# A change to a kernel

A Trainium2 kernel in raw Bass. Each change is traced through the code before it is run; then its result is given, and at the end why.

## The inputs

The reference program's inputs, by name, type and shape:

~~~text
L0_attn_x: float32 [8, 256, 128]
L0_attn_W_qkv: float32 [128, 384]
L0_attn_b_qkv: float32 [384]
L0_attn_A_qkv: float32 [128, 8]
L0_attn_B_qkv: float32 [8, 384]
L0_attn_W_proj: float32 [128, 128]
L0_attn_b_proj: float32 [128]
L0_attn_A_proj: float32 [128, 8]
L0_attn_B_proj: float32 [8, 128]
L0_ffn_weight_fp8: float32 [128, 128]
L0_ffn_bias: float32 [128]
L0_ffn_input_scale: float32 [1]
L0_ffn_weight_scale: float32 [1]
L1_attn_W_in: float32 [128, 512]
L1_attn_conv_w: float32 [256, 1, 4]
L1_attn_conv_b: float32 [256]
L1_attn_W_xproj: float32 [256, 33]
L1_attn_w_dt: float32 [256]
L1_attn_b_dt: float32 [256]
L1_attn_A_log: float32 [256, 16]
L1_attn_D_param: float32 [256]
L1_attn_W_out: float32 [256, 128]
L1_ffn_router_w: float32 [8, 128]
L1_ffn_w1: float32 [8, 128, 512]
L1_ffn_b1: float32 [8, 512]
L1_ffn_w2: float32 [8, 512, 128]
L1_ffn_b2: float32 [8, 128]
~~~

## The kernel

This version passes the check below. Parts that the changes do not touch are left out, as marked.

~~~python
from contextlib import ExitStack
import concourse.bass as bass
from concourse import mybir
F32 = mybir.dt.float32
BF16 = mybir.dt.bfloat16
I32 = mybir.dt.int32
U32 = mybir.dt.uint32
ALU = mybir.AluOpType
ACT = mybir.ActivationFunctionType
AX = mybir.AxisListType.X
P = 128
EPS = 1e-5
HEADS, HD = 16, 8
PAIRS = HEADS // 2
T = 512
TT = T // P
SEQ = 256
NB = T // SEQ
# ... lines 19 to 25 left out
EXPERTS = 8
# ... lines 27 to 33 left out
LAG_V = LAG + 2
SLOTS_A = 10
SLOTS_F = 10
SPLIT = JOBS - 4
SLOTS_S = 9
T_SILU = 31
TAIL = 38
STEPS_B = 12
CONSTS = 8
CFRONT, CSPLIT, CCOMMIT, CBACK = 17, 17, 1, 19
STACK = len(QPARTS) * HD
class Chain:
    def __init__(self, eng, sem, stage, per):
        self.eng, self.sem, self.base, self.per, self.n = eng, sem, stage * per, per, 0
    def link(self, ins):
        self.n += 1
        ins.then_inc(self.sem, 1)
        self.eng.wait_ge(self.sem, self.base + self.n)
# ... lines 52 to 58 stand in the diff
    CAP = -(-3 * N // (2 * EXPERTS))
    SLOTS = EXPERTS * CAP
    ST = CAP // P
    assert CAP % P == 0
    with ExitStack() as ctx:
        def sb(name, shape, dt=F32):
            return ctx.enter_context(nc.sbuf_tensor(name, shape, dt))
        def psum(name, shape=(P, 512), dt=F32):
            return ctx.enter_context(nc.psum_tensor(name, list(shape), dt))
        def sem(name):
            return ctx.enter_context(nc.semaphore(name))
# ... lines 70 to 86 left out
        wout = sb("wout", [P, DB, P])
        rwT = sb("rwT", [P, EXPERTS])
        bqs = sb("bqs", [P, 1])
        aneg = sb("aneg", [P, DB, STATES])
        key8 = sb("key8", [P, TT, EXPERTS])
        key8i = sb("key8i", [P, TT, EXPERTS], I32)
        dump = sb("dump", [P, TT])
# ... lines 94 to 100 stand in the diff
            a = cols[:, NCOL:NCOL + n]
            NCOL += n
            return a
        bqc, bkc = col(1), col(1)
        convw = col(DB * TAPS)
# ... lines 106 to 111 left out
        xT = sb("xT", [P, T])
        qparts = sb("qparts", [P, 2, 3, T], BF16)
        qs = sb("qs", [P, NB, PAIRS, SEQ], BF16)
        ks = sb("ks", [P, PAIRS, T], BF16)
# ... lines 116 to 119 left out
        qf = sb("qf", [P, 2, T])
        oq = sb("oq", [P, 4, T])
# ... lines 122 to 124 left out
        oT = sb("oT", [P, T])
        x1 = sb("x1", [P, TT, P])
        x2n = sb("x2n", [P, TT, P])
        norms = [[sb(f"{what}{n}", [P, TT] + rest) for what, rest in
                  (("st6", [6]), ("mv", [2]), ("vpe", []), ("negmean", []), ("rstd", []), ("shift", []))]
                 for n in range(2)]
        pre = sb("pre", [P, DB, T])
        qc, qm = pre[:, 0, :], pre[:, 1, :]
        x2T = sb("x2T", [P, T])
        xq = x2T[:]
        xpad = sb("xpad", [P, DB, NB, SEQ + TAPS - 1])
        cacc = sb("cacc", [P, DB, T])
        xn = sb("xn", [P, DB, T])
        szn = sb("szn", [P, DB, T])
        bcf = sb("bcf", [2 * STATES, T])
        x2 = sb("x2", [P, TT, P])
        xc = sb("xc", [P, DB, T])
        sz = sb("sz", [P, DB, T])
        dlt = sb("dlt", [P, DB, T])
        dx = sb("dx", [P, DB, T])
        brep = [sb(f"brep{n}", [P, NC, T]) for n in range(2)]
        crep = [sb(f"crep{n}", [P, NC, T]) for n in range(2)]
# ... lines 147 to 153 stand in the diff
        lg = sb("lg", [P, TT, EXPERTS])
        lge = sb("lge", [P, TT, EXPERTS])
# ... lines 156 to 167 stand in the diff
        b1c = sb("b1c", [P, EXPERTS, FB])
        yall = brep[0][:].rearrange("p n t -> p (n t)").rearrange("p (t c) -> p t c", c=P)
        E = [psum("E0"), psum("E1")]
        M = [psum("M0"), psum("M1")]
        V = psum("V")
        GF = psum("GF")
# ... lines 174 to 176 left out
        zeroed = sem("zeroed")
        consts = sem("consts")
# ... lines 179 to 194 left out
        varb_ready, rstdb_ready = sem("varb_ready"), sem("rstdb_ready")
        powf, powb = sem("powf"), sem("powb")
# ... lines 197 to 207 left out
        b_pe, b_act, b_dve = sem("b_pe"), sem("b_act"), sem("b_dve")
        BPE, BACT, BDVE = 4, 4, 4
        scattered = sem("scattered")
        c_att, c_front, c_back = sem("c_att"), sem("c_front"), sem("c_back")
        c_commit = sem("c_commit")
        b1_in = sem("b1_in")
        passed = sem("passed")
# ... lines 215 to 221 stand in the diff
        out_done = sem("out_done")
        block = ctx.enter_context(nc.Block())
        LOADS_A, LOADS = 5, 9
        PREP_DVE = 17
        def wait(eng, signal, count):
            if not isinstance(count, int) or count > 0:
                eng.wait_ge(signal, count)
        def wait_apart(eng, signal, count):
            wait(eng, signal, count)
            eng.sem_inc(passed, 1)
        def is_first(g):
            return isinstance(g, int) and g == 0
        def stages(eng, phase, between):
# ... lines 235 to 242 left out
            with eng.Fori(1, GROUPS - 2) as g:
# ... lines 244 to 246 left out
            phase(1, GROUPS - 1, GROUPS - 2, GROUPS - 3)
            between(None, GROUPS - 3, GROUPS - 2)
            phase(0, None, GROUPS - 1, GROUPS - 2)
            phase(1, None, GROUPS - 1, GROUPS - 2)
            between(None, GROUPS - 2, GROUPS - 1)
            phase(0, None, None, GROUPS - 1)
            phase(1, None, None, GROUPS - 1)
            between(None, GROUPS - 1, None)
# ... lines 255 to 263 left out
        def down_count(e):
            return 1 + EPE * e + FB + (2 if e + 1 < EXPERTS else 1)
        @block.sync
        def _(sp):
            def load(signal, *pairs):
                for dst, src in pairs:
                    sp.dma_start(dst, src).then_inc(signal, 16)
            load(wa_in, (wqkv[:], wqkv_in), (aq[:], aqkvT_in[:, 0:P]), (bq[:], aqkvT_in[:, P:]), (cols[:], cols_in),
                 (rows[:], rows_in.partition_broadcast(P)))
            def load_rest():
                load(w_in, (wproj[:], wproj_in), (ap_[:], aprojT_in[:, 0:P]), (bp[:], aprojT_in[:, P:]),
                     (wf[:], wfp8T_in), (scales[:], scales_in.partition_broadcast(P)), (win[:], win_in),
# ... lines 276 to 283 stand in the diff
                if c >= 2 and which == 0:
                    wait_apart(sp, u_ready, 3 * (8 * s_ + 2 * (c - 1)))
                if c >= 2 and which == 1:
                    wait_apart(sp, h_ready, 2 * (8 * s_ + 2 * (c - 1)))
                sp.dma_start(dst[:], bcd[bass.ds(s_, 1), row:row + NC, :].rearrange("o n t -> o (n t)")
                                 .to_broadcast([P, NC * T]).rearrange("p (n t) -> p n t", n=NC)).then_inc(signal, 16)
            def load_x(a):
                wait_apart(sp, qkv_mm, 3 * a)
                sp.dma_start(xT[:], xT_in_d[:, bass.ds(a * T, T)]).then_inc(xT_in, 16)
            def store_part(a, r):
                if r < 2:
                    sp.wait_ge(q_read, 4 * a + 3 + r)
                else:
                    sp.wait_ge(parts_ready, a + 1)
                for n, order in enumerate((QPARTS, KPARTS)):
                    for m, part in enumerate(order):
                        if part == r:
                            sp.dma_start(parts[n][:, m], qparts[:, n, r, :]).then_inc(parts_out, 16)
            def load_stacks(a):
                wait_apart(sp, parts_out, 16 * 2 * len(QPARTS) * (a + 1))
                wait_apart(sp, qk_mm, 32 * a)
                if is_first(a):
                    sp.wait_ge(prep_dve, 5)
                for i in range(2):
                    q_rows, k_rows = (parts[n].rearrange("(j i) n d t -> i (n d) j t", i=2)[i] for n in range(2))
                    for b in range(NB):
                        sp.dma_start(qs[64 * i:64 * i + STACK, b], q_rows[:, :, b * SEQ:(b + 1) * SEQ]
                                     ).then_inc(stack_in[i], 16)
                    sp.dma_start(ks[64 * i:64 * i + STACK], k_rows).then_inc(stack_in[i], 16)
            def between(a, g, f):
# ... lines 314 to 318 left out
                if f is not None:
                    wait_apart(sp, bc_out, 16 * (f + 1))
                    wait_apart(sp, h_ready, 2 * 8 * f)
# ... lines 322 to 328 left out
            def phase(part, a, f, s_, nxt=None):
                if f is not None and part == 0:
                    wait_apart(sp, committed, f)
                    sp.dma_start(xtok[:], x_in_d[bass.ds(f * T, T), :].rearrange("(t p) c -> p t c", p=P)
# ... lines 333 to 335 left out
                for t, k, n in subslots(part, a, f, s_):
                    if n == 3 and a is not None and k < 8:
                        q = k
                        b, j = q // 4, 2 * (q % 4)
                        sp.wait_ge(mrow_ready, 8 * a + q + 1)
                        for i in range(2):
                            dst = qs[64 * i + STACK:64 * i + STACK + 1, b, j:j + 2, :]
                            sp.dma_start(dst.rearrange("o j (a t) -> o (j a) t", a=2),
# ... lines 344 to 350 left out
                if f is not None and part == 1:
                    sp.wait_ge(f_act, FACT * f + 10)
                    sp.dma_start(bcd[bass.ds(f, 1), :, :].rearrange("o n t -> (o n) t"), bcf[:]).then_inc(bc_out, 16)
                if nxt is not None:
                    store_part(nxt, 2)
            stages(sp, phase, between)
            sp.wait_ge(y_mm, 8 * GROUPS)
            for e in range(EXPERTS):
# ... lines 359 to 364 stand in the diff
                    sp.wait_ge(e_dve, e - 1)
                sp.dma_start(w1s[w], w1_in[e]).then_inc(we_in[w], 16)
                sp.dma_start(w2s[w], w2_in[e].rearrange("(f p) d -> p f d", p=P)).then_inc(we_in[w], 16)
                sp.dma_start(b2s[w], b2_in[e].partition_broadcast(P)).then_inc(we_in[w], 16)
                if e == 1:
                    sp.wait_ge(scattered, 16 * TILES)
# ... lines 371 to 376 stand in the diff
                             x3all[:, g * TT:(g + 1) * TT, :]).then_inc(out_done, 16)
            sp.wait_ge(out_done, 16 * GROUPS)
        @block.tensor
        def _(pe):
# ... lines 381 to 383 left out
            def turn(dst, src, n=TT):
                for t in range(n):
                    last = pe.transpose(dst[:, t * P:(t + 1) * P], src[:, t, :], ident[:])
                return last
            def attend_qk(a):
                pe.wait_ge(xT_in, 16 * (a + 1))
                wait(pe, max_read, 32 * a - 1)
                pe.matmul(M[0][:], wqkv[:, 0:P], xT[:], start=True, stop=True).then_inc(qkv_mm, 1)
                wait(pe, max_read, 32 * a)
                pe.matmul(M[1][:], wqkv[:, P:2 * P], xT[:], start=True, stop=True).then_inc(qkv_mm, 1)
# ... lines 394 to 399 left out
            def max_head(a, q, n):
# ... lines 401 to 407 left out
                for t in range(2):
                    last = pe.matmul(M[n % 2][:, t * SEQ:(t + 1) * SEQ],
# ... lines 410 to 447 left out
            def front(g, t):
                F, A, D = FPE * g, FACT * g, FDVE * g
                if t < 4:
# ... lines 451 to 455 left out
                    turn(GF, oq[:, :, t * P:(t + 1) * P]).then_inc(f_pe, 1)
                if t == 5:
                    pe.wait_ge(f_dve, D + 4)
                    turn(GF, otok).then_inc(f_pe, 1)
                if t == 7:
                    pe.wait_ge(f_act, A + 1)
                    pe.wait_ge(f_pool, FPOOL * g + 1)
                    product_and_rest(GF, oT, wproj, xtok).then_inc(f_pe, 1)
                if t == 11:
                    pe.wait_ge(f_act, A + 2)
                    turn(GF, x1).then_inc(f_pe, 1)
                if t == 15:
                    pe.wait_ge(f_dve, D + 5)
                    pe.wait_ge(f_pool, FPOOL * g + 2)
                    product_and_rest(GF, xq, wf, xtok).then_inc(f_pe, 1)
                if t == 19:
                    pe.wait_ge(f_act, A + 3)
                    turn(GF, x2n).then_inc(f_pe, 1)
                if t in (21, 23, 25, 27):
                    n = (t - 21) // 2
                    pe.wait_ge(f_act, A + 4 + n)
                    pe.matmul(GF[:], win[:, n * P:(n + 1) * P], x2T[:], start=True, stop=True
                              ).then_inc(f_pe, 1)
                if t == T_SILU + 1:
                    pe.wait_ge(f_act, A + 9)
                    for eb in range(DB):
                        last = pe.matmul(GF[0:32, :], wx[:, eb, 1:33], xn[:, eb, :], start=(eb == 0), stop=(eb == 1))
                    last.then_inc(f_pe, 1)
                if t in (T_SILU + 2, T_SILU + 4):
                    db = (t - T_SILU - 2) // 2
                    pe.wait_ge(f_act, A + 10 + db)
                    for eb in range(DB):
                        last = pe.matmul(GF[:], wd[:, eb, db * P:(db + 1) * P], xn[:, eb, :],
                                         start=(eb == 0), stop=(eb == 1))
                    last.then_inc(f_pe, 1)
            def product_and_rest(dst, xT_, w, rest):
                for m in range(TT):
                    pe.matmul(dst[:, m * P:(m + 1) * P], xT_[:, m * P:(m + 1) * P], w[:], start=True, stop=False)
                    last = pe.matmul(dst[:, m * P:(m + 1) * P], ident[:], rest[:, m, :], start=False, stop=True)
                return last
            def back(g, t, W):
                if t == 0:
                    pe.wait_ge(b_dve, BDVE * g + 1)
                    for m in range(TT):
                        for db in range(DB):
                            pe.matmul(W[:, m * P:(m + 1) * P], yg[:, db, m * P:(m + 1) * P], wout[:, db, :],
                                      start=(db == 0), stop=False)
                        last = pe.matmul(W[:, m * P:(m + 1) * P], ident[:], x2[:, m, :], start=False, stop=True)
# ... lines 504 to 510 stand in the diff
                        last = pe.matmul(W[:, m * 8:(m + 1) * 8], x3T[:, m * P:(m + 1) * P], rwT[:],
                                         start=True, stop=True)
                    last.then_inc(b_pe, 1)
                if t == 8:
                    pe.wait_ge(b_dve, BDVE * g + 3)
                    counts = W[:, 0:TT * EXPERTS].rearrange("p (t e) -> p t e", t=TT)
                    pe.matmul(counts, tri[:], oh[:], start=True, stop=False, skip_group_check=True)
                    for v in range(TT - 1):
                        pe.matmul(counts[:, v + 1:], ones[:], oh[:, v:v + 1, :].to_broadcast([P, TT - 1 - v, EXPERTS]),
                                  start=False, stop=(v == TT - 2), skip_group_check=True)
                    for m in range(TT):
                        last = pe.matmul(W[:, 32:40], ones[:], oh[:, m, :], start=(m == 0), stop=(m == TT - 1))
                    last.then_inc(b_pe, 1)
            def phase(part, a, f, s_, nxt=None):
                for t, k, n in subslots(part, a, f, s_):
# ... lines 526 to 539 left out
                    if back_of(s_) is not None:
                        back(back_of(s_), t, Y[1] if a is not None else M[1])
                    if nxt is not None and t == JOBS:
                        attend_qk(nxt)
            def between(a, g, f):
# ... lines 545 to 548 left out
                if is_first(a):
                    pe.wait_ge(w_in, 16 * LOADS)
                    pe.matmul(GF[:, 0:P], ap_[:], bp[:], start=True, stop=True).then_inc(prep_pe, 1)
                    pe.wait_ge(consts, CONSTS)
                    pe.wait_ge(prep_dve, PREP_DVE)
                if g is not None and f is None:
                    for t in range(STEPS_B):
                        back(g, t, M[1])
            stages(pe, phase, between)
            def e_turn(e):
# ... lines 559 to 565 stand in the diff
                w = e % 2
                pe.wait_ge(we_in[w], 48 * (e // 2 + 1))
                pe.wait_ge(e_act, EACT * e + 1)
                for f, bank in enumerate((E[0], E[1], M[0], V)):
                    if e >= 1:
                        pe.wait_ge(e_act, EACT * (e - 1) + 2 + f)
                    pe.matmul(bank[:, 0:CAP], w1s[w][:, f * P:(f + 1) * P], xeT[w], start=True, stop=True
                              ).then_inc(e_pe, 1)
                if e + 1 < EXPERTS:
                    e_turn(e + 1)
                pe.wait_ge(e_act, EACT * e + 1 + FB)
                if e >= 2:
                    pe.wait_ge(e_dve, e - 1)
                for t in range(ST):
# ... lines 580 to 582 left out
                last.then_inc(e_pe, 1)
        @block.scalar
        def _(act):
            act.dma_start(b1c[:], b1c_in).then_inc(b1_in, 16)
            act.wait_ge(wa_in, 16 * LOADS_A)
            act.activation(aneg[:].rearrange("p b n -> p (b n)"), alog, ACT.Exp).then_inc(prep_act, 1)
            def attend_pre(a, step):
                if step == 0:
                    wait(act, parts_ready, a)
                    act.wait_ge(qkv_mm, 3 * a + 1)
                    act.activation(qf[:, 0, :], M[0][:], ACT.Identity, bias=bqs[:, 0:1], scale=HD ** -0.5
                                   ).then_inc(q_read, 1)
                    act.wait_ge(qkv_mm, 3 * a + 2)
                    act.activation(qf[:, 1, :], M[1][:], ACT.Identity, bias=bkc).then_inc(q_read, 1)
                if step == 1:
                    wait(act, parts_out, 16 * 2 * len(QPARTS) * a)
                    act.wait_ge(q_read, 4 * a + 2)
                    act.copy(qparts[:, :, 0, :], qf[:]).then_inc(q_read, 1)
                if step == 2:
                    act.wait_ge(q_split, a + 1)
                    act.copy(qparts[:, :, 1, :], qf[:]).then_inc(q_read, 1)
# ... lines 604 to 608 left out
            def read_values(a, q):
# ... lines 610 to 613 left out
                act.copy(oq[:, q % 4, b * SEQ:(b + 1) * SEQ], V[:, 0:SEQ]).then_inc(ov_read, 1)
# ... lines 615 to 624 left out
            def norm_apply(norm, signal, count, src, dst):
                act.wait_ge(signal, count)
                rstd, shift = norm[4], norm[5]
                for t in range(TT):
                    last = act.activation(dst[:, t, :], src[:, t, :], ACT.Identity, bias=shift[:, t:t + 1],
                                          scale=rstd[:, t:t + 1])
                return last
            def tiles(bank):
                return bank[:].rearrange("p (t c) -> p t c", c=P)
            def front(g, t):
                F = FPE * g
                if t == 5:
                    act.wait_ge(f_pe, F + 5)
                    act.copy(oT[:], GF[:]).then_inc(f_act, 1)
                if t == 10:
                    norm_apply(norms[0], rstdf_ready, 2 * g + 1, tiles(GF), x1).then_inc(f_act, 1)
                if t == 18:
                    norm_apply(norms[0], rstdf_ready, 2 * g + 2, tiles(GF), x2n).then_inc(f_act, 1)
                if t == 20:
                    act.wait_ge(f_pe, F + 9)
                    act.copy(x2T[:], GF[:]).then_inc(f_act, 1)
                if t in (22, 24):
                    db = (t - 22) // 2
                    act.wait_ge(f_pe, F + 10 + db)
                    act.copy(xpad[:, db, :, TAPS - 1:], GF[:].rearrange("p (b t) -> p b t", b=NB)
                             ).then_inc(f_act, 1)
                if t in (26, 28):
                    db = (t - 26) // 2
                    act.wait_ge(f_pe, F + 12 + db)
                    act.copy(szn[:, db, :], GF[:]).then_inc(f_act, 1)
# ... lines 655 to 659 left out
                if t == T_SILU + 1:
                    act.wait_ge(f_pe, F + 14)
                    act.copy(bcf[:], GF[0:32, :]).then_inc(f_act, 1)
                if t in (T_SILU + 3, T_SILU + 5):
                    db = (t - T_SILU - 3) // 2
                    act.wait_ge(f_pe, F + 15 + db)
                    act.activation(pre[:, db, :], GF[:], ACT.Identity, bias=bdt[:, db:db + 1]).then_inc(f_act, 1)
                if t == T_SILU + 6:
                    act.wait_ge(f_dve, FDVE * g + 7)
                    act.activation(cacc[:], cacc[:], ACT.Exp).then_inc(f_act, 1)
                    act.wait_ge(f_act, FACT * g + 13)
# ... lines 671 to 684 stand in the diff
                        v = t - LAG_V - 4
                        if v >= 0 and v % 4 == 0:
                            read_values(a, v // 4)
                        if 0 <= t - LAG < JOBS:
                            exp_head(a, (t - LAG) // 4, (t - LAG) % 4)
# ... lines 690 to 696 left out
                    if back_of(s_) is not None:
                        back(back_of(s_), t, Y[1] if a is not None else M[1])
                    if nxt is not None and JOBS <= t < JOBS + 3:
                        attend_pre(nxt, t - JOBS)
            def between(a, g, f):
# ... lines 702 to 707 left out
                if g is not None and f is None:
                    for t in range(STEPS_B):
                        back(g, t, M[1])
            stages(act, phase, between)
            act.wait_ge(b1_in, 16)
            for e in range(EXPERTS):
                act.wait_ge(e_pe, turn_count(e))
                act.copy(xeT[e % 2], (GF, M[1])[e % 2][:, 0:CAP]).then_inc(e_act, 1)
                for f, bank in enumerate((E[0], E[1], M[0], V)):
                    act.wait_ge(e_pe, up_count(e, f))
                    if e >= 1 and f == 0:
                        act.wait_ge(e_pe, down_count(e - 1))
                    act.activation(hT[f], bank[:, 0:CAP], ACT.Gelu, bias=b1c[:, e, f:f + 1]).then_inc(e_act, 1)
            for g in range(GROUPS):
                norm_apply(norms[g % 2], rstdb_ready, GROUPS + g + 1, res4[g % 2], x3all[:, g * TT:(g + 1) * TT, :]
                           ).then_inc(z_act, 1)
        @block.vector
        def _(dve):
            prep = Chain(dve, prep_dve, 0, PREP_DVE)
            dve.wait_ge(wa_in, 16 * LOADS_A)
            prep.link(dve.tensor_scalar(bqs[:], bqc, HD ** -0.5, None, ALU.mult))
            dve.wait_ge(prep_pe, 1)
            prep.link(dve.scalar_tensor_tensor(wqkv[:], E[0][:, 0:384], 2.0, wqkv[:], ALU.mult, ALU.add))
            prep.link(dve.memset(vaug[:], 0.0))
            prep.link(dve.memset(vaug[:, :, :, HD:HD + 1], 1.0))
            def prepare_rest():
                prep.link(dve.memset(ks[:], 1.0))
                for n in range(2):
                    prep.link(dve.memset(mx[n][:], 0.0))
                dve.wait_ge(w_in, 16 * LOADS)
                dve.wait_ge(consts, CONSTS)
                dve.wait_ge(prep_act, 1)
                prep.link(dve.tensor_scalar(aneg[:], aneg[:], -1.0, None, ALU.mult))
                for eb in range(DB):
                    prep.link(dve.tensor_scalar(wd[:, eb, :], wdt_row, wx[:, eb, 0:1], None, ALU.mult))
                prep.link(dve.tensor_scalar(wf[:], wf[:], scales[:, 0:1], scales[:, 1:2], ALU.mult, ALU.mult))
                prep.link(dve.reciprocal(rscale[:], scales[:, 0:1]))
                prep.link(dve.tensor_copy(key8[:], key8i[:]))
                prep.link(dve.tensor_copy(dump[:], dumpi[:]))
                prep.link(dve.memset(carry[:], 0.0))
                prep.link(dve.memset(xpad[:], 0.0))
                dve.wait_ge(prep_pe, 2)
                prep.link(dve.scalar_tensor_tensor(wproj[:], GF[:, 0:P], 2.0, wproj[:], ALU.mult, ALU.add))
                prep.done()
            def norm_stats(norm, src, ch, ready):
                st6, mv, vpe, negmean = norm[:4]
                for t in range(TT):
# ... lines 755 to 757 left out
                wait_apart(dve, ch.sem, ch.base + ch.n)
# ... lines 759 to 761 left out
                dve.tensor_scalar(negmean[:], mv[:, :, 0], -1.0, None, ALU.mult)
                dve.tensor_scalar(vpe[:], mv[:, :, 1], EPS, None, ALU.add).then_inc(ready, 1)
            def tiles(bank):
                return bank[:].rearrange("p (t c) -> p t c", c=P)
# ... lines 766 to 774 left out
            def attend_v(a):
                dve.wait_ge(qkv_mm, 3 * a + 3)
                dve.tensor_tensor(vaug[:, :, :, 0:HD], V[:].rearrange("p (t h d) -> p t h d", t=TT, d=HD),
                                  bv_row.rearrange("p (h d) -> p h d", d=HD).unsqueeze(1)
                                  .to_broadcast([P, TT, HEADS, HD]), ALU.add).then_inc(vaug_ready, 1)
            def head_max(a, q, n):
                dve.wait_ge(max_mm, 32 * a + 4 * q + n + 1)
                c = 4 * (n % 2) + 2 * (n // 2)
                dve.tensor_reduce(mx[q % 2][:, c:c + 2], M[n % 2][:].rearrange("p (t k) -> p t k", t=2), AX, ALU.max,
# ... lines 784 to 791 left out
            def scan_half(g, st, half):
# ... lines 793 to 796 left out
                dve.tensor_tensor_scan(ub, da[st % 2][:, at, :].rearrange("p n t -> p (n t)"), ub, 0.0,
                                       ALU.mult, ALU.add).then_inc(scanned, 1)
            def gate_half(g, st, half):
# ... lines 800 to 805 left out
            def front(g, t, ch):
# ... lines 807 to 821 left out
                if t == 13:
                    ch.link(dve.tensor_scalar(qm.bitcast(I32), qc.bitcast(I32), 0x7F800000, None, ALU.bitwise_and))
                    ch.link(dve.tensor_scalar(qm, qm, 2.0 ** -6, 1.5 * 2.0 ** 20, ALU.max, ALU.mult))
                if t == 14:
                    ch.link(dve.tensor_tensor(qc, qc, qm, ALU.add))
                    dve.tensor_tensor(xq, qc, qm, ALU.subtract).then_inc(f_dve, 1)
                if t == 16:
                    dve.wait_ge(f_pe, F + 8)
                    norm_stats(norms[0], tiles(GF), ch, varf_ready)
                if 24 <= t < 24 + TAPS + 1:
                    for db in range(DB):
# ... lines 833 to 838 left out
                        dst = cacc[:, db, :].rearrange("p (b t) -> p b t", b=NB)
                        w = convw[:, db * TAPS + k:db * TAPS + k + 1]
                        if k == 0:
                            last = dve.tensor_scalar(dst, src, w, convb[:, db:db + 1], ALU.mult, ALU.add)
                        else:
                            last = dve.scalar_tensor_tensor(dst, src, w, dst, ALU.mult, ALU.add)
# ... lines 845 to 848 left out
                if t == T_SILU + 5:
                    dve.wait_ge(f_act, A + 12)
                    dve.scalar_tensor_tensor(cacc[:], pre[:], -1.0, pre[:], ALU.mult, ALU.min).then_inc(f_dve, 1)
            def y_out(g):
                dve.wait_ge(y_mm, 8 * (g + 1))
                for db in range(DB):
                    last = dve.scalar_tensor_tensor(yg[:, db, :], xc[:, db, :], dpar[:, db:db + 1], Y[db][:],
                                                    ALU.mult, ALU.add)
                last.then_inc(y_in, 1)
                dve.wait_ge(y_in, g + 1)
                dve.tensor_tensor(yg, yg, sz[:], ALU.mult).then_inc(b_dve, 1)
            def commit(f):
                ch = Chain(dve, c_commit, f, CCOMMIT)
                dve.wait_ge(f_act, FACT * (f + 1))
                ch.link(dve.scalar_tensor_tensor(dlt[:], pre[:], 0.0, cacc[:], ALU.max, ALU.add))
                dve.tensor_tensor(dx[:], dlt[:], xn[:], ALU.mult).then_inc(committed, 1)
# ... lines 865 to 867 left out
            def phase(part, a, f, s_, nxt=None):
                ch = Chain(dve, c_front, f, CFRONT) if f is not None else None
                if part == 1 and f is not None:
                    ch.n = CSPLIT
# ... lines 872 to 881 stand in the diff
                        max_rows(a, k)
                    if bg is not None:
                        back(bg, t, Y[1] if a is not None else M[1], chb, s_)
                    if s_ is not None and t == 4 * SLOTS_S - (1 if f is None else 0):
# ... lines 886 to 894 left out
                if ch is not None and part == 0:
                    assert ch.n == CSPLIT, ch.n
                if ch is not None and part == 1:
                    ch.done()
            def between(a, g, f):
# ... lines 900 to 906 left out
                if g is not None and f is None:
                    ch = Chain(dve, c_back, g, CBACK)
                    for t in range(STEPS_B):
                        back(g, t, M[1], ch, None)
                    ch.done()
            def back(g, t, W, ch, f):
                if t == 1:
                    dve.wait_ge(b_pe, BPE * g + 1)
                    norm_stats(norms[1], tiles(W), ch, varb_ready)
                    if f is not None:
                        dve.tensor_copy(x2[:], x2n[:])
                top, total, prob, kmax, pos, first, kept, slot = (r4[:, n, :] for n in range(8))
                wide = lambda a: a.unsqueeze(2).to_broadcast([P, TT, EXPERTS])
                if t == 5:
                    dve.wait_ge(b_pe, BPE * g + 3)
                    ch.link(dve.tensor_copy(lg[:].rearrange("p t e -> p (t e)"), W[:, 0:TT * EXPERTS]))
                    ch.link(dve.tensor_reduce(top, lg[:], AX, ALU.max))
                    dve.tensor_tensor(lg[:], lg[:], wide(top), ALU.subtract).then_inc(b_dve, 1)
                if t == 7:
                    dve.wait_ge(b_dve, BDVE * g + 2)
                    ch.link(dve.scalar_tensor_tensor(oh[:], lg[:], 0.0, key8[:], ALU.is_ge, ALU.mult))
                    ch.link(dve.tensor_reduce(kmax, oh[:], AX, ALU.max))
                    dve.tensor_tensor(oh[:], key8[:], wide(kmax), ALU.is_equal).then_inc(b_dve, 1)
                if t == 8:
                    dve.wait_ge(b_act, BACT * g + 3)
                    ch.link(dve.tensor_reduce(total, lge[:], AX, ALU.add))
                    ch.link(dve.reciprocal(prob, total))
                    dve.tensor_scalar(first, kmax, -float(CAP), float(CAP * EXPERTS), ALU.mult, ALU.add)
                    dve.wait_ge(b_pe, BPE * g + 4)
                    ch.link(dve.tensor_tensor(lge[:], W[:, 0:TT * EXPERTS].rearrange("p (t e) -> p t e", t=TT),
                                              carry[:].unsqueeze(1).to_broadcast([P, TT, EXPERTS]), ALU.add))
                    ch.link(dve.tensor_tensor(lge[:], lge[:], oh[:], ALU.mult))
                    dve.tensor_tensor(carry[:], carry[:], W[:, 32:32 + EXPERTS], ALU.add)
                    ch.link(dve.tensor_reduce(pos, lge[:], AX, ALU.add))
                    ch.link(dve.tensor_scalar(kept, pos, float(CAP), None, ALU.is_le))
# ... lines 942 to 960 stand in the diff
                ch = Chain(dve, c_back, 0, CBACK * GROUPS + 4 * (g + 1))
                ch.n = CBACK * GROUPS + 4 * g
                res = res4[g % 2]
                if g >= 2:
# ... lines 965 to 971 stand in the diff
                ch.link(dve.tensor_tensor(res, got, mine, ALU.add))
                norm_stats(norms[g % 2], res, ch, varb_ready)
                ch.done()
        @block.gpsimd
        def _(pool):
            pool.memset(zeros[:], 0.0).then_inc(consts, 1)
            pool.memset(ident[:], 0.0).then_inc(consts, 1)
            pool.memset(ones[:], 1.0).then_inc(consts, 1)
            pool.memset(mhalf[:], -0.5).then_inc(consts, 1)
            pool.iota(key8i[:], pattern=[[0, TT], [-1, EXPERTS]], base=EXPERTS, channel_multiplier=0
                      ).then_inc(consts, 1)
            pool.iota(dumpi[:], pattern=[[P, TT]], base=SLOTS, channel_multiplier=1).then_inc(consts, 1)
            pool.wait_ge(consts, 6)
            pool.affine_select(out=ident[:], in_=ident[:], compare_op=ALU.not_equal, fill=1.0, base=0,
                               pattern=[[-1, P]], channel_multiplier=1).then_inc(consts, 1)
            pool.affine_select(out=tri[:], in_=ones[:], compare_op=ALU.is_ge, fill=0.0, base=0,
                               pattern=[[1, P]], channel_multiplier=-1).then_inc(consts, 1)
            assert CONSTS == 8
            def power(norm, ready, own, signal, count):
                vpe, negmean, rstd, shift = norm[2:]
                pool.wait_ge(ready, count)
                pool.tensor_tensor(rstd[:], vpe[:], mhalf[:], ALU.pow).then_inc(own, 1)
                pool.wait_ge(own, count)
                pool.tensor_tensor(shift[:], negmean[:], rstd[:], ALU.mult).then_inc(signal, 1)
            def increments(g, st, half):
                c, db, at = st // DB, st % DB, slice(2 * half, 2 * half + 2)
                if half == 0:
# ... lines 999 to 1001 left out
                    if st == 2:
                        wait(pool, b_pe, BPE * (g - 1) + 1)
                    if st >= 3:
                        pool.wait_ge(y_mm, 8 * g + st - 2)
                pool.tensor_tensor(u[st % 3][:, at, :], brep[c % 2][:, at, :],
                                   dx[:, db, :].unsqueeze(1).to_broadcast([P, 2, T]), ALU.mult).then_inc(u_ready, 1)
            def forget(g, st):
                wait_apart(pool, da_ready, 8 * g + st + 1)
                pool.memset(da[st % 2][:].rearrange("p n (b t) -> p n b t", b=NB)[:, :, :, 0:1], 0.0
                            ).then_inc(u_ready, 1)
            def fold(g, st):
                pool.wait_ge(h_ready, 2 * (8 * g + st + 1))
                ub = u[st % 3]
                pool.tensor_tensor(ub[:, 0:2, :], ub[:, 0:2, :], ub[:, 2:4, :], ALU.add).then_inc(a_ready, 1)
            def front(g, t):
                if t == 3:
                    pool.wait_ge(x_in, 16 * (g + 1))
                    pool.tensor_tensor(xtok[:], xtok[:], bproj_row.unsqueeze(1).to_broadcast([P, TT, P]), ALU.add
                                       ).then_inc(f_pool, 1)
                if t == 9:
                    power(norms[0], varf_ready, powf, rstdf_ready, 2 * g + 1)
                if t == 12:
                    pool.wait_ge(f_act, FACT * g + 2)
                    pool.tensor_tensor(xtok[:], x1[:], bff_row.unsqueeze(1).to_broadcast([P, TT, P]), ALU.add
                                       ).then_inc(f_pool, 1)
                if t == 17:
# ... lines 1028 to 1034 stand in the diff
            def phase(part, a, f, s_, nxt=None):
                bg = back_of(s_) if part == 0 else None
                if s_ is not None and part == 0:
                    increments(s_, 0, 0)
                    forget(s_, 0)
                    increments(s_, 0, 1)
                for t, k, n in subslots(part, a, f, s_):
                    if f is not None:
                        front(f, t)
                    if bg is not None and t == 2:
                        power(norms[1], varb_ready, powb, rstdb_ready, bg + 1)
# ... lines 1046 to 1055 left out
                        pool.wait_ge(scattered, 16 * TT * (bg + 1))
            def between(a, g, f):
                if g is not None and f is None:
                    power(norms[1], varb_ready, powb, rstdb_ready, g + 1)
                    scatter(g)
# ... lines 1061 to 1079 stand in the diff
    from concourse.bass_utils import run_bass_kernel_spmd as run
    a = {k: np.asarray(v) for k, v in inputs.items()}
    x = a["L0_attn_x"]
    B, S, C = x.shape
    flat = x.reshape(B * S, C)
    by_block = lambda v: v.reshape(DB, P, -1).transpose(1, 0, 2).reshape(P, -1)
    bq = a["L0_attn_b_qkv"]
    arrays = {
        "xT": flat.T, "x": flat,
        "wqkv": a["L0_attn_W_qkv"], "abqkv": np.concatenate([a["L0_attn_A_qkv"].T, a["L0_attn_B_qkv"]], 1),
        "wproj": a["L0_attn_W_proj"], "abproj": np.concatenate([a["L0_attn_A_proj"].T, a["L0_attn_B_proj"]], 1),
        "rows": np.concatenate([bq[2 * C:], a["L0_attn_b_proj"], a["L0_ffn_bias"], a["L1_attn_w_dt"]]),
        "cols": np.concatenate([bq[0:C, None], bq[C:2 * C, None], by_block(a["L1_attn_conv_w"]),
                                by_block(a["L1_attn_conv_b"]), by_block(a["L1_attn_D_param"]),
                                by_block(a["L1_attn_b_dt"]), by_block(a["L1_attn_A_log"])], 1),
        "wfp8T": a["L0_ffn_weight_fp8"].T,
        "scales": np.concatenate([a["L0_ffn_input_scale"], a["L0_ffn_weight_scale"]]),
        "win": a["L1_attn_W_in"], "wx": a["L1_attn_W_xproj"], "wout": a["L1_attn_W_out"],
        "rwT": a["L1_ffn_router_w"].T, "w1": a["L1_ffn_w1"],
        "b1c": a["L1_ffn_b1"].reshape(EXPERTS, FB, P).transpose(2, 0, 1),
        "w2": a["L1_ffn_w2"], "b2": a["L1_ffn_b2"],
    }
    arrays = {"in_" + k: np.ascontiguousarray(v) for k, v in arrays.items()}
    nc = bacc.Bacc("TRN2", target_bir_lowering=False, num_devices=1)
# ... lines 1104 to 1114 stand in the diff
~~~

## The check

Each version is built for the chip and then run in the instruction-level simulator with its race detector on. The run must end, and the outputs must be finite and agree with the reference within bounds. A version can fail by a data race, a semaphore race, a deadlock, NaN or inf, wrong values, a read of memory that it has not written, or a refusal by the build. The simulator fills memory that was never written with NaN and refuses most reads of bytes that still belong to an earlier tile.

## Change 1, to the kernel above

~~~diff
--- before.py
+++ after.py
@@ -52,7 +52,7 @@
     def done(self):
         assert self.n == self.per, (self.n, self.per)
 def layers(nc, xT_in_d, x_in_d, wqkv_in, aqkvT_in, wproj_in, aprojT_in, rows_in, cols_in, wfp8T_in, scales_in,
-           win_in, wx_in, wout_in, rwT_in, w1_in, b1c_in, w2_in, b2_in, buf, eo, parts, bcd, out):
+           win_in, wx_in, wout_in, rwT_in, w1_in, b1c_in, w2_in, b2_in, buf, y, parts, bcd, out):
     N = x_in_d.shape[0]
     GROUPS = N // T
     TILES = N // P
@@ -94,7 +94,7 @@
         dumpi = sb("dumpi", [P, TT], I32)
         mhalf = sb("mhalf", [P, TT])
         carry = sb("carry", [P, EXPERTS])
-        zeros = sb("zeros", [P, P])
+        zeros = sb("zeros", [P, P + 1])
         NCOL = 0
         def col(n):
             nonlocal NCOL
@@ -147,7 +147,7 @@
         da = [sb(f"da{n}", [P, NC, T]) for n in range(2)]
         u = [sb(f"u{n}", [P, NC, T]) for n in range(3)]
         yg = u[2][:, 0:DB, :]
-        x3 = sb("x3", [P, TT, P])
+        x3 = sb("x3", [P, TT, P + 1])
         res4 = [brep[1][:, n, :].rearrange("p (t c) -> p t c", c=P) for n in range(2)]
         x3T = x2T
         x3all = sb("x3all", [P, TILES, P])
@@ -156,12 +156,13 @@
         oh = sb("oh", [P, TT, EXPERTS], BF16)
         r4 = sb("r4", [P, 8, TT])
         sidx = sb("sidx", [P, TT], U32)
-        gidx = sb("gidx", [P, TILES], U32)
+        mark = [sb(f"mark{n}", [P, ST]) for n in range(2)]
+        eidx = [sb(f"eidx{n}", [P, ST], U32) for n in range(2)]
         gate = sb("gate", [P, TILES])
         w1s = [da[0][:, n, :] for n in range(2)]
         w2s = [da[0][:, 2 + n, :].rearrange("p (f d) -> p f d", d=P) for n in range(2)]
         b2s = [da[1][:, 0, n * P:(n + 1) * P] for n in range(2)]
-        xe = [da[1][:, 1 + n, 0:CAP].rearrange("p (t c) -> p t c", c=P) for n in range(2)]
+        xe = [da[1][:, 1 + n, 0:ST * (P + 1)].rearrange("p (t c) -> p t c", c=P + 1) for n in range(2)]
         xeT = [da[1][:, 3, 0:CAP], u[0][:, 0, 0:CAP]]
         hT = [u[0][:, 1, 0:CAP], u[0][:, 2, 0:CAP], u[0][:, 3, 0:CAP], u[1][:, 0, 0:CAP]]
         ye = [u[1][:, 1 + n, 0:CAP].rearrange("p (t c) -> p t c", c=P) for n in range(2)]
@@ -215,7 +216,8 @@
         we_in = [sem("we_in0"), sem("we_in1")]
         tok_in = [sem("tok_in0"), sem("tok_in1")]
         eo_out = [sem("eo_out0"), sem("eo_out1")]
-        e_pe, e_act, e_dve = sem("e_pe"), sem("e_act"), sem("e_dve")
+        e_pe, e_act, e_dve, e_idx = sem("e_pe"), sem("e_act"), sem("e_dve"), sem("e_idx")
+        c_exp = sem("c_exp")
         EPE, EACT = 2 + FB, 1 + FB
         gathered = [sem(f"gathered{g}") for g in range(GROUPS)]
         z_act = sem("z_act")
@@ -276,8 +278,10 @@
                      (wx[:], wx_in.rearrange("(b p) n -> p b n", p=P)),
                      (wout[:], wout_in.rearrange("(b p) n -> p b n", p=P)), (rwT[:], rwT_in))
                 sp.wait_ge(consts, CONSTS)
-                for r in range(SLOTS // P):
-                    sp.dma_start(buf[r * P:(r + 1) * P, :], zeros[:]).then_inc(zeroed, 16)
+                for dst, n in ((buf[0:SLOTS, :], SLOTS // P), (y[0:N, :], TILES)):
+                    dst = dst.rearrange("(r p) c -> p r c", p=P)
+                    sp.dma_start(dst, zeros[:, 0:dst.shape[2]].unsqueeze(1).to_broadcast([P, n, dst.shape[2]])
+                                 ).then_inc(zeroed, 16)
             def load_states(s_, c, which):
                 dst, signal = (brep, crep)[which][c % 2], (b_in, c_in)[which][c % 2]
                 row = which * STATES + NC * c
@@ -359,6 +363,7 @@
                 w = e % 2
                 if e >= 2:
                     sp.wait_ge(e_pe, turn_count(e - 2))
+                    sp.wait_ge(e_idx, e - 1)
                     sp.dma_start(xe[w], buf[e * CAP:(e + 1) * CAP, :].rearrange("(t p) c -> p t c", p=P)
                                  ).then_inc(tok_in[w], 16)
                     sp.wait_ge(e_pe, down_count(e - 2))
@@ -371,6 +376,11 @@
                     for w in range(2):
                         sp.dma_start(xe[w], buf[w * CAP:(w + 1) * CAP, :].rearrange("(t p) c -> p t c", p=P)
                                      ).then_inc(tok_in[w], 16)
+            for w in range(2):
+                sp.wait_ge(eo_out[w], 16 * ST * (EXPERTS // 2))
+            for g in range(GROUPS):
+                sp.dma_start(yall[:, g * TT:(g + 1) * TT, :], y[g * T:(g + 1) * T, :].rearrange("(t p) c -> p t c", p=P)
+                             ).then_inc(gathered[g], 16)
             for g in range(GROUPS):
                 sp.wait_ge(z_act, g + 1)
                 sp.dma_start(out[g * T:(g + 1) * T, :].rearrange("(t p) c -> p t c", p=P),
@@ -504,7 +514,7 @@
                     last.then_inc(b_pe, 1)
                 if t == 4:
                     pe.wait_ge(b_act, BACT * g + 1)
-                    turn(W, x3).then_inc(b_pe, 1)
+                    turn(W, x3[:, :, 0:P]).then_inc(b_pe, 1)
                 if t == 5:
                     pe.wait_ge(b_act, BACT * g + 2)
                     for m in range(TT):
@@ -559,7 +569,7 @@
                 pe.wait_ge(tok_in[e % 2], 16 * (e // 2 + 1))
                 if e >= 2:
                     pe.wait_ge(e_act, EACT * (e - 2) + 1)
-                turn((GF, M[1])[e % 2], xe[e % 2], ST).then_inc(e_pe, 1)
+                turn((GF, M[1])[e % 2], xe[e % 2][:, :, 0:P], ST).then_inc(e_pe, 1)
             pe.wait_ge(b_dve, BDVE * GROUPS)
             e_turn(0)
             for e in range(EXPERTS):
@@ -671,14 +681,14 @@
                     act.activation(cacc[:], cacc[:], ACT.Ln, bias=1.0).then_inc(f_act, 1)
             def back(g, t, W):
                 if t == 3:
-                    norm_apply(norms[1], rstdb_ready, g + 1, tiles(W), x3).then_inc(b_act, 1)
+                    norm_apply(norms[1], rstdb_ready, g + 1, tiles(W), x3[:, :, 0:P]).then_inc(b_act, 1)
                 if t == 4:
                     act.wait_ge(b_pe, BPE * g + 2)
                     act.copy(x3T[:], W[:]).then_inc(b_act, 1)
                 if t == 6:
                     act.wait_ge(b_dve, BDVE * g + 2)
                     act.activation(lge[:], lg[:], ACT.Exp).then_inc(b_act, 1)
-                    act.copy(x3all[:, bass.ds(g * TT, TT), :], x3[:]).then_inc(b_act, 1)
+                    act.copy(x3all[:, bass.ds(g * TT, TT), :], x3[:, :, 0:P]).then_inc(b_act, 1)
             def phase(part, a, f, s_, nxt=None):
                 for t, k, n in subslots(part, a, f, s_):
                     if a is not None:
@@ -872,10 +882,10 @@
                 bg = back_of(s_) if part == 0 else None
                 chb = Chain(dve, c_back, bg, CBACK) if bg is not None else None
                 for t, k, n in subslots(part, a, f, s_):
+                    if s_ is not None and k < 8:
+                        (scan_half, gate_half)[n % 2](s_, k, n // 2)
                     if a is not None and k < 8:
                         head_max(a, k, n)
-                    if s_ is not None and k < 8:
-                        (scan_half, gate_half)[n % 2](s_, k, n // 2)
                     if f is not None:
                         front(f, t, ch)
                     if a is not None and n == 3 and k < 8:
@@ -942,19 +952,24 @@
                     ch.link(dve.tensor_tensor(gate[:, bass.ds(g * TT, TT)], prob, kept, ALU.mult))
                     ch.link(dve.tensor_scalar(slot, pos, float(CAP), -1.0, ALU.min, ALU.add))
                     ch.link(dve.tensor_tensor(slot, slot, first, ALU.add))
-                    dve.tensor_copy(gidx[:, bass.ds(g * TT, TT)], slot)
+                    dve.tensor_copy(x3[:, :, P], dump[:])
                     ch.link(dve.tensor_tensor(pos, slot, dump[:], ALU.subtract))
                     ch.link(dve.tensor_tensor(pos, pos, kept, ALU.mult))
                     ch.link(dve.tensor_tensor(pos, pos, dump[:], ALU.add))
                     ch.link(dve.tensor_scalar(dump[:], dump[:], float(T), None, ALU.add))
                     dve.tensor_copy(sidx[:], pos).then_inc(b_dve, 1)
             stages(dve, phase, between)
+            ch = Chain(dve, c_exp, 0, 2 * EXPERTS)
             for e in range(EXPERTS):
                 w = e % 2
+                dve.wait_ge(tok_in[w], 16 * (e // 2 + 1))
+                if e >= 2:
+                    dve.wait_ge(eo_out[w], 16 * ST * (e // 2))
+                ch.link(dve.tensor_scalar(mark[w][:], xe[w][:, :, P], 0.0, float(SLOTS + N), ALU.is_equal, ALU.mult))
+                ch.link(dve.scalar_tensor_tensor(mark[w][:], xe[w][:, :, P], -float(SLOTS), mark[w][:], ALU.add, ALU.add))
+                dve.tensor_copy(eidx[w][:], mark[w][:]).then_inc(e_idx, 1)
                 dve.wait_ge(we_in[w], 48 * (e // 2 + 1))
                 dve.wait_ge(e_pe, down_count(e))
-                if e >= 2:
-                    dve.wait_ge(eo_out[w], 16 * (e // 2))
                 dve.tensor_tensor(ye[w], Y[w][:, 0:CAP].rearrange("p (t c) -> p t c", c=P),
                                   b2s[w].unsqueeze(1).to_broadcast([P, ST, P]), ALU.add).then_inc(e_dve, 1)
             for g in range(GROUPS):
@@ -965,7 +980,7 @@
                     dve.wait_ge(z_act, g - 1)
                 mine = x3all[:, g * TT:(g + 1) * TT, :]
                 got = yall[:, g * TT:(g + 1) * TT, :]
-                dve.wait_ge(gathered[g], 16 * TT)
+                dve.wait_ge(gathered[g], 16)
                 dve.wait_ge(b_act, BACT * GROUPS)
                 ch.link(dve.tensor_tensor(got, got, gate[:, g * TT:(g + 1) * TT].unsqueeze(2)
                                           .to_broadcast([P, TT, P]), ALU.mult))
@@ -1028,7 +1043,7 @@
                     power(norms[0], varf_ready, powf, rstdf_ready, 2 * g + 2)
             def scatter(g):
                 wait_apart(pool, b_dve, BDVE * (g + 1))
-                pool.wait_ge(zeroed, 16 * (SLOTS // P))
+                pool.wait_ge(zeroed, 16 * 2)
                 for t in range(TT):
                     pool.indirect_dma_start(buf, bass.IndirectOffsetOnAxis(ap=sidx[:, t:t + 1], axis=0),
                                             x3[:, t, :], None).then_inc(scattered, 16)
@@ -1061,19 +1076,14 @@
             pool.wait_ge(w_in, 16 * LOADS)
             stages(pool, phase, between)
             for e in range(EXPERTS):
+                w = e % 2
                 pool.wait_ge(e_dve, e + 1)
-                pool.dma_start(eo[e * CAP:(e + 1) * CAP, :].rearrange("(t p) c -> p t c", p=P), ye[e % 2]
-                               ).then_inc(eo_out[e % 2], 16)
-            pool.wait_ge(eo_out[0], 16 * (EXPERTS // 2))
-            pool.wait_ge(eo_out[1], 16 * (EXPERTS // 2))
-            for g in range(GROUPS + 1):
-                if g < GROUPS:
-                    for t in range(g * TT, (g + 1) * TT):
-                        pool.indirect_dma_start(yall[:, t, :], None, eo,
-                                                bass.IndirectOffsetOnAxis(ap=gidx[:, t:t + 1], axis=0)
-                                                ).then_inc(gathered[g], 16)
-                if g >= 1:
-                    power(norms[(g - 1) % 2], varb_ready, powb, rstdb_ready, GROUPS + g)
+                pool.wait_ge(e_idx, e + 1)
+                for t in range(ST):
+                    pool.indirect_dma_start(y, bass.IndirectOffsetOnAxis(ap=eidx[w][:, t:t + 1], axis=0),
+                                            ye[w][:, t, :], None).then_inc(eo_out[w], 16)
+            for g in range(GROUPS):
+                power(norms[g % 2], varb_ready, powb, rstdb_ready, GROUPS + g + 1)
 def kernel(**inputs):
     import numpy as np
     import concourse.bacc as bacc
@@ -1104,11 +1114,11 @@
     args = [nc.dram_tensor(k, v.shape, F32, kind="ExternalInput").ap() for k, v in arrays.items()]
     N = B * S
     slots = EXPERTS * -(-3 * N // (2 * EXPERTS))
-    buf = nc.dram_tensor("slots_in", (slots + N, C), F32, kind="Internal").ap()
-    eo = nc.dram_tensor("slots_out", (slots, C), F32, kind="Internal").ap()
+    buf = nc.dram_tensor("slots", (slots + N, C + 1), F32, kind="Internal").ap()
+    y = nc.dram_tensor("expert_rows", (N + 1, C), F32, kind="Internal").ap()
     parts = [nc.dram_tensor(f"parts{n}", (HEADS, len(QPARTS), HD, T), BF16, kind="Internal").ap() for n in range(2)]
     bcd = nc.dram_tensor("b_and_c", (N // T, 2 * STATES, T), F32, kind="Internal").ap()
     out = nc.dram_tensor("out_0", (N, C), F32, kind="ExternalOutput").ap()
-    layers(nc, *args, buf, eo, parts, bcd, out)
+    layers(nc, *args, buf, y, parts, bcd, out)
     r = run(nc, [arrays], core_ids=[0])
     return r.results[0]["out_0"].reshape(B, S, C)
~~~

### Trace

1. Hunks in order.
   - Signature: `eo` becomes `y`.
   - `zeros` becomes [P, 129], and `x3` becomes [P, TT, 129].
   - `gidx` goes. `mark` and `eidx` (two each, [P, ST]) come. `xe` slices grow to `ST*(P+1)`.
   - Semaphores `e_idx` and `c_exp` are added.
   - Sync: two broadcast DMAs zero `buf` and `y`; a wait on `e_idx` is added before the `xe` reload; plain loads of `y` into `yall` follow the experts.
   - Tensor and scalar: `x3` and `xe` are sliced to 0:P.
   - Vector: scan/gate now precede `head_max`; column P of `x3` takes `dump`; an index computation is added per expert; the `eo_out` wait moves; `gathered` is awaited at 16.
   - Pool: the `zeroed` count is 32; the expert store becomes an indirect scatter to `y`; the gathers vanish.
   - Host: `buf` is [slots+N, C+1] and `y` is [N+1, C].

2. Sizes. `CAP = 3N/16` must be a multiple of 128 and fit one bank (`bank[:, 0:CAP]`, 512 fp32). N = 2048 gives CAP 384, ST 3, SLOTS 3072, GROUPS 4, TILES 16. `xe` takes 387 of T = 512 columns in `da[1][:, 1+n]`, so it does not reach the next row, where `xeT[0]` sits. SBUF growth is a few bytes per partition, partly offset by `gidx`.

3. Zeroing. The destination `"(r p) c -> p r c"` is [128, 24, 129] for `buf` and [128, 16, 128] for `y`; the sources are `zeros[:, 0:129]` and `zeros[:, 0:128]` with a step of 0 in the middle. The Trainium skill's DMA page allows a source to repeat. Each DMA adds 16, and `pool.wait_ge(zeroed, 16 * 2)` needs both in full. `zeros` is complete before `sp.wait_ge(consts, CONSTS)` passes. Row N of `y` is not zeroed; the loads read only `y[g*T:(g+1)*T]`, so at most row 2047.

4. Column P of `x3`. `dump` starts as SLOTS + 128t + p, and `tensor_copy(x3[:, :, P], dump[:])` comes before `dump` gains T. Group 0 stores 3072..3583, group 1 3584..4095, group 3 ends at 5119. The copy has no increment of its own, but VectorE's queue is strict FIFO, and the later `sidx` copy carries the `b_dve` increment. `scatter` waits for `BDVE * (g + 1)`. Its source is 129 wide, like a row of `buf`.

5. Can the column be overwritten while group g-1's scatter still reads it? Pool waits for `scattered, 16 * TT * (bg + 1)` before its next `power(norms[1], ...)`. ScalarE's `norm_apply` waits on that result through `rstdb_ready`, then raises `b_act`. VectorE writes the column only after `b_act, BACT * g + 3`. The scatter has ended by then. ScalarE's `x3all` copy reads only 0:P, so it does not meet the column write.

6. `CBACK`: the old `gidx` copy was unlinked and so is its replacement, so the chain count stays at 19.

7. Index values per expert. An occupied slot holds SLOTS + token: the mark is 0, and the second instruction gives the token number. An empty slot holds 0 from the zeroing: the mark is 5120, and 0 - 3072 + 5120 = 2048 = N. `y` has 2049 rows, so this is in bounds. All values are exact in fp32. Inputs are SBUF tensors starting at partition 0, legal for VectorE. The two links order `mark`, then the `eidx` copy raises `e_idx`. `c_exp` reaches 16, as its chain expects.

8. Reuse of `xe`, `eidx` and `ye`.
   - At e = 2, sync waits for `turn_count(0)` and `e_idx >= 1`, covering both readers of `xe[0]`.
   - At e = 3 it waits for 2, and at e = 7 for 6, which covers expert 5.
   - VectorE at e = 2 waits for `eo_out[0] >= 48` before writing `mark[0]`, `eidx[0]` and later `ye[0]`.
   - Three DMAs share that semaphore, but pool's expert 2 scatters need `e_idx >= 3`, raised after this wait, so no later increment can fill the count.
   - At e = 6 the value is 144, from experts 0, 2 and 4.

9. Do the new waits close a cycle? VectorE's index for 0 needs only `tok_in[0]`, loaded by sync at its e = 1 after `scattered`. Tensor's `e_turn(2)` needs sync's e = 2 load, which needs `e_idx >= 1`: available. `e_turn(3)` runs inside expert 2 and needs `e_idx >= 2`; index 1 follows `ye[0]`, which needs `down_count(0)`, already issued by tensor. In general `e_turn(e+1)` needs index e-1, after `ye` of e-2 and the scatter of e-3. Every edge points backward; no cycle.

10. Final loads. Sync waits for 16*3*4 = 192 on each `eo_out[w]`, the full count of four experts. `yall` is `brep[0]`; sync passed `y_mm, 8 * GROUPS` earlier, after its users. Each `gathered[g]` receives one DMA and is awaited at 16. Token t*P + p lands at `yall[p, t]`, matching `x3all`. An unkept token reads zero, and its gate is zero. The pool tail only runs `power`, fed by `norm_stats`; the wait on `z_act` still protects `norms[g % 2]`.

11. Swap in VectorE's phase. `scan_half(k, n)` now waits before `head_max(k, n)`. For st >= 3 its input comes from pool's `y_mm, 8 * g + st - 2`, the product of state st-3. Could tensor be stuck on `max_read` before that product? The visible waits on M bind a bank to the use two before it, and `head_max` falls back by at most one call, while the product belongs to a state three earlier. The tensor subslot code and the body of `scan_half` are left out, so the exact slack cannot be counted. `max_rows(k-1)` still precedes scan k, so sync's `mrow_ready` wait for the preceding k is not held back. No printed line closes a cycle.

12. Row N. SLOTS = 1.5N, so at least 1024 slots are empty and all scatter to row 2048. Pool issues ST scatters per expert with no wait between, so several DMAs write that row unordered. The skill's DMA page says a duplicate index keeps one writer's data and that DMAs on one engine are not ordered. Does the value matter? Nothing reads row N. Occupied rows are unique, one slot per token. It remains a write against a write in DRAM, which a detector resolving actual scattered addresses could report. The earlier scatters into `buf` likewise have TT in flight on one tensor with distinct rows, so whole-tensor overlap is not what is judged; that does not settle equal rows.

13. Weighing. Values, counts, bounds and reuse close. The riskiest new access is the shared dump row of step 12, harmless in value because the loads stop at `y[0:N]`; a race report there is possible. Next is the swap of step 11, a possible hang that no printed line supports. The forecast is a pass, with the race as the main alternative.

Verdict before the run: it passes the check (chance of passing: 68 in 100).

### Result

The version failed with a data race.

~~~text
RaceCondition: Single-core race (core 0)
WRITE(expert_rows) without proper synchronization with prior op WRITE(expert_rows) that updates eo_out0 to 32, but this WRITE only waited on eo_out0 >= 0. Both are SDMA packets (numbered per (queue, engine) ring, over the whole run, in the order their producers registered them): prior is packets on SWDGE queue 0 (qPoolDynamic) engines 0,1,2,3,4,5,6,7,8,9,10,11,12,13,14,15 (#17 on engine 0); current is packets on SWDGE queue 0 (qPoolDynamic) engines 0,1,2,3,4,5,6,7,8,9,10,11,12,13,14,15 (#18 on engine 0): the two DMAs spray these bytes over their engines differently (or the simulator does not k [cut]
Prior Instruction I-5381 :  PL DMACopy out=[dt.float32@expert_rows_set:[[128, 2049], [1, 128]]] in=[dt.float32@u1_set+640:[[2048, 128], [1, 128]], dt.uint32@eidx0_set+1:[[3, 128], [1, 1]], R[Pool_last_index_5379]] queue=qPoolDynamic mode=Copy oob_is_err=True cce_op=AluOpType.bypass single_packet=False ant_dge_precooked=False  update:S[eo_out0]+=16
Current Instruction I-5384 :  PL DMACopy out=[dt.float32@expert_rows_set:[[128, 2049], [1, 128]]] in=[dt.float32@u1_set+768:[[2048, 128], [1, 128]], dt.uint32@eidx0_set+2:[[3, 128], [1, 1]], R[Pool_last_index_5382]] queue=qPoolDynamic mode=Copy oob_is_err=True cce_op=AluOpType.bypass single_packet=False ant_dge_precooked=False  update:S[eo_out0]+=16
~~~

## Trying a fix

Step 12 found it. The prior write I-5381 (`eidx0` column 1, `eo_out0` to 32) and the current I-5384 (column 2, waited on 0) are expert 0's scatters t = 1 and 2, sharing dump row 2048. Every empty slot needs its own row, across experts too.

~~~diff
--- before.py
+++ after.py
@@ -960,5 +960,5 @@
                     dve.tensor_copy(sidx[:], pos).then_inc(b_dve, 1)
             stages(dve, phase, between)
-            ch = Chain(dve, c_exp, 0, 2 * EXPERTS)
+            ch = Chain(dve, c_exp, 0, 3 * EXPERTS)
             for e in range(EXPERTS):
                 w = e % 2
@@ -966,5 +966,6 @@
                 if e >= 2:
                     dve.wait_ge(eo_out[w], 16 * ST * (e // 2))
-                ch.link(dve.tensor_scalar(mark[w][:], xe[w][:, :, P], 0.0, float(SLOTS + N), ALU.is_equal, ALU.mult))
+                ch.link(dve.scalar_tensor_tensor(mark[w][:], xe[w][:, :, P], 0.0, dump[:, 0:ST], ALU.is_equal, ALU.mult))
+                ch.link(dve.tensor_scalar(dump[:], dump[:], float(CAP), None, ALU.add))
                 ch.link(dve.scalar_tensor_tensor(mark[w][:], xe[w][:, :, P], -float(SLOTS), mark[w][:], ALU.add, ALU.add))
                 dve.tensor_copy(eidx[w][:], mark[w][:]).then_inc(e_idx, 1)
@@ -1116,5 +1117,5 @@
     slots = EXPERTS * -(-3 * N // (2 * EXPERTS))
     buf = nc.dram_tensor("slots", (slots + N, C + 1), F32, kind="Internal").ap()
-    y = nc.dram_tensor("expert_rows", (N + 1, C), F32, kind="Internal").ap()
+    y = nc.dram_tensor("expert_rows", (N + slots, C), F32, kind="Internal").ap()
     parts = [nc.dram_tensor(f"parts{n}", (HEADS, len(QPARTS), HD, T), BF16, kind="Internal").ap() for n in range(2)]
     bcd = nc.dram_tensor("b_and_c", (N // T, 2 * STATES, T), F32, kind="Internal").ap()
~~~

After the four groups `dump` holds 5120 + 128t + p, and it gains 384 per expert. Less 3072, an empty slot gets row 2048 + its slot number, at most 5119 of 5120 rows, so no row is written twice. The added link orders the update of `dump`; the chain reaches 24. Token rows keep their values and the loads still stop at row 2047. The remaining risk is a later fault that the first one hid, in the final loads or the tail. Chance of passing: 85 in 100.

The patched version passed the check.

The run confirms distinct spare rows for empty slots; it was not run on a chip. The patch cures the fault with no wait between scatters, keeps the whole change and costs a larger `y` and one link per expert, which carries VectorE's own wait on `c_exp`. "across experts too" is needed only for neighbours: e and e+2 are ordered by `eo_out[w]`. "no row is written twice" is false: token rows are zeroed first, ordered by `zeroed`. No other place needs mending.

## Why change 1 failed

Two writes of one row need an order even when nothing reads it. The rule comes from the message, and the Trainium skill's DMA page agrees: the same engine and queue do not order two DMAs. Before the change each expert stored its own rows of `eo`, and the gathers' repeated indices only read.

On a chip the order of these writes is equally open, but the loads read only `y[0:N]`, so row N's content reaches no output; the objection is the checker's. No chip run shows it.

The trace in hindsight. Step 12 found the exact place, then step 13 discounted it: "harmless in value because the loads stop at `y[0:N]`". The check fails on unordered writes to the same memory whether or not anyone reads them, so harmlessness could not close it. Step 12's remark that the `buf` scatters do not settle equal rows was right, and pointed at the difference: `sidx` rows are distinct (a kept slot or an own `dump` row), `eidx` rows are not.

Step 8 holds for buffer reuse across experts; its waits start at `if e >= 2` and order nothing among the ST scatters of one expert, nor between experts 0 and 1. The patched version keeps step 11's swap and passes.

To carry over. When a gather is turned into a scatter, check that indices are distinct across all DMAs in flight, the dump row for unused entries included; a shared row that nobody reads still fails a race check.
